# Loading the last expert's down-projection weights into a gate-weight buffer that has fallen free

A Trainium2 kernel in raw Bass, reviewed for correctness before it was run.

## The reference

~~~python
import numpy as np
import jax
import jax.numpy as jnp
def _softmax(x, axis=-1):
    return jax.nn.softmax(x, axis=axis)
def _gelu(x):
    return jax.nn.gelu(x, approximate=True)
def _silu(x):
    return jax.nn.silu(x)
def _sigmoid(x):
    return jax.nn.sigmoid(x)
def _layernorm(x, axis=-1, eps=1e-05):
    m = jnp.mean(x, axis=axis, keepdims=True)
    v = jnp.var(x, axis=axis, keepdims=True)
    return (x - m) / jnp.sqrt(v + eps)
def _scatter_add(tgt, idx, src, axis=0):
    return tgt.at[idx].add(src)
def _segment_sum(src, seg, n):
    return jax.ops.segment_sum(src, seg, n)
kernel_name = 'mk_perceiver_d1_seqx_r2_2ac3cc'
def setup_inputs(seed: int=0):
    np.random.seed(seed)
    _w = jnp.asarray
    def _rec_inputs():
        import jax
        import jax.numpy as jnp
        _rk = jax.random.key(seed)
        x = 7.22e-05 + 1 * jax.random.normal(jax.random.fold_in(_rk, 1), (8, 64, 512), jnp.float32)
        _lenS = 64 - jax.random.randint(jax.random.fold_in(_rk, 7), (8,), 0, max(1, 64 // 4) + 1, jnp.int32)
        _lenS2 = 512 - jax.random.randint(jax.random.fold_in(_rk, 8), (8,), 0, max(1, 512 // 4) + 1, jnp.int32)
        _ctx_1024P = jax.random.normal(jax.random.fold_in(_rk, 11), (8, 16, 512), jnp.float32)
        _ctx_1024c = jax.random.dirichlet(jax.random.fold_in(_rk, 511), 0.3 * jnp.ones((16,), jnp.float32), (8, 512))
        _ctx_1024t = jnp.einsum('bsk,bkd->bsd', _ctx_1024c, _ctx_1024P)
        _ctx_1024t = _ctx_1024t * jax.lax.rsqrt(jnp.mean(jnp.square(_ctx_1024t)) + 1e-12) * 0.953939
        ctx_1024 = 4.13588e-05 + 0.999923 * (_ctx_1024t + 0.3 * jax.random.normal(jax.random.fold_in(_rk, 611), (8, 512, 512), jnp.float32))
        return (x, ctx_1024)
    x, ctx_1024 = _rec_inputs()
    def _L0_xattn_setup():
        import jax, jax.numpy as jnp
        import numpy as np
        B, S, D, H = (4, 1024, 512, 16)
        HD = D // H
        key = jax.random.key(seed)
        ks = jax.random.split(key, 11)
        s = 1.0 / np.sqrt(D)
        return {'q': jax.random.normal(ks[0], (B, S, D), jnp.float32), 'k': jax.random.normal(ks[1], (B, S, D), jnp.float32), 'v': jax.random.normal(ks[2], (B, S, D), jnp.float32), 'Wq': jax.random.normal(ks[3], (D, D), jnp.float32) * s, 'bq': jnp.zeros((D,), jnp.float32), 'Wk': jax.random.normal(ks[4], (D, D), jnp.float32) * s, 'bk': jnp.zeros((D,), jnp.float32), 'Wv': jax.random.normal(ks[5], (D, D), jnp.float32) * s, 'bv': jnp.zeros((D,), jnp.float32), 'Wo': jax.random.normal(ks[6], (D, D), jnp.float32) * s, 'bo': jnp.zeros((D,), jnp.float32)}
    _L0_xattn_all = _L0_xattn_setup()
    _L0_xattn_in = {k: v for k, v in _L0_xattn_all.items() if k in ('Wq', 'bq', 'Wk', 'bk', 'Wv', 'bv', 'Wo', 'bo')}
    del _L0_xattn_all
    def _L0_attn_setup():
        import jax, jax.numpy as jnp
        import numpy as np
        DIM = 512
        HEADS = 16
        HEAD_DIM = DIM // HEADS
        FEAT = 128
        B, N = (4, 2048)
        def _elu1(x):
            return jnp.where(x > 0, x + 1.0, jnp.exp(x))
        key = jax.random.key(seed)
        k_x, k_qkv, k_proj, k_wo, k_bo = jax.random.split(key, 5)
        x = jax.random.normal(k_x, (B, N, DIM), dtype=jnp.float32)
        w_qkv = jax.random.normal(k_qkv, (DIM, 3 * DIM), dtype=jnp.float32) * (1.0 / np.sqrt(DIM))
        proj_matrix = jax.random.normal(k_proj, (HEADS, HEAD_DIM, FEAT), dtype=jnp.float32) * (1.0 / np.sqrt(HEAD_DIM))
        w_out = jax.random.normal(k_wo, (DIM, DIM), dtype=jnp.float32) * (1.0 / np.sqrt(DIM))
        b_out = jax.random.normal(k_bo, (DIM,), dtype=jnp.float32) * 0.01
        return {'x': x, 'w_qkv': w_qkv, 'proj_matrix': proj_matrix, 'w_out': w_out, 'b_out': b_out}
    _L0_attn_all = _L0_attn_setup()
    _L0_attn_in = {k: v for k, v in _L0_attn_all.items() if k in ('w_qkv', 'proj_matrix', 'w_out', 'b_out')}
    del _L0_attn_all
    def _L0_ffn_setup():
        import jax, jax.numpy as jnp
        import numpy as np
        B, S, D = (4, 2048, 512)
        E, F_EXP = (16, 1024)
        F_C = 2.0
        F_SH = 1024
        key = jax.random.key(seed)
        ks = jax.random.split(key, 8)
        s = 0.02
        return {'hidden_states': jax.random.normal(ks[0], (B, S, D), jnp.float32), 'gate_w': jax.random.normal(ks[1], (E, D), jnp.float32) * s, 'Wg': jax.random.normal(ks[2], (E, F_EXP, D), jnp.float32) * s, 'Wu': jax.random.normal(ks[3], (E, F_EXP, D), jnp.float32) * s, 'Wd': jax.random.normal(ks[4], (E, D, F_EXP), jnp.float32) * s, 'Ws_g': jax.random.normal(ks[5], (F_SH, D), jnp.float32) * s, 'Ws_u': jax.random.normal(ks[6], (F_SH, D), jnp.float32) * s, 'Ws_d': jax.random.normal(ks[7], (D, F_SH), jnp.float32) * s}
    _L0_ffn_all = _L0_ffn_setup()
    _L0_ffn_in = {k: v for k, v in _L0_ffn_all.items() if k in ('gate_w', 'Wg', 'Wu', 'Wd', 'Ws_g', 'Ws_u', 'Ws_d')}
    del _L0_ffn_all
    return {'x': x, 'ctx_1024': ctx_1024, 'L0_xattn_Wq': _L0_xattn_in['Wq'], 'L0_xattn_bq': _L0_xattn_in['bq'], 'L0_xattn_Wk': _L0_xattn_in['Wk'], 'L0_xattn_bk': _L0_xattn_in['bk'], 'L0_xattn_Wv': _L0_xattn_in['Wv'], 'L0_xattn_bv': _L0_xattn_in['bv'], 'L0_xattn_Wo': _L0_xattn_in['Wo'], 'L0_xattn_bo': _L0_xattn_in['bo'], 'L0_attn_w_qkv': _L0_attn_in['w_qkv'], 'L0_attn_proj_matrix': _L0_attn_in['proj_matrix'], 'L0_attn_w_out': _L0_attn_in['w_out'], 'L0_attn_b_out': _L0_attn_in['b_out'], 'L0_ffn_gate_w': _L0_ffn_in['gate_w'], 'L0_ffn_Wg': _L0_ffn_in['Wg'], 'L0_ffn_Wu': _L0_ffn_in['Wu'], 'L0_ffn_Wd': _L0_ffn_in['Wd'], 'L0_ffn_Ws_g': _L0_ffn_in['Ws_g'], 'L0_ffn_Ws_u': _L0_ffn_in['Ws_u'], 'L0_ffn_Ws_d': _L0_ffn_in['Ws_d']}
def reference(x, ctx_1024, L0_xattn_Wq, L0_xattn_bq, L0_xattn_Wk, L0_xattn_bk, L0_xattn_Wv, L0_xattn_bv, L0_xattn_Wo, L0_xattn_bo, L0_attn_w_qkv, L0_attn_proj_matrix, L0_attn_w_out, L0_attn_b_out, L0_ffn_gate_w, L0_ffn_Wg, L0_ffn_Wu, L0_ffn_Wd, L0_ffn_Ws_g, L0_ffn_Ws_u, L0_ffn_Ws_d):
    import jax
    import jax.numpy as jnp
    def _L0_xattn_ref(q, k, v, Wq, bq, Wk, bk, Wv, bv, Wo, bo):
        import jax, jax.numpy as jnp
        import numpy as np
        B, S, D, H = (4, 1024, 512, 16)
        HD = D // H
        b, n, _ = q.shape
        qh = (q @ Wq + bq).reshape(b, n, H, HD)
        kh = (k @ Wk + bk).reshape(b, k.shape[1], H, HD)
        vh = (v @ Wv + bv).reshape(b, v.shape[1], H, HD)
        scale = 1.0 / np.sqrt(HD)
        scores = jnp.einsum('blhe,bshe->bhls', qh, kh)
        attn = jax.nn.softmax(scale * scores, axis=-1)
        out = jnp.einsum('bhls,bshd->blhd', attn, vh)
        out = out.reshape(b, n, H * HD)
        return out @ Wo + bo
    def _L0_attn_ref(x, w_qkv, proj_matrix, w_out, b_out):
        import jax, jax.numpy as jnp
        import numpy as np
        DIM = 512
        HEADS = 16
        HEAD_DIM = DIM // HEADS
        FEAT = 128
        B, N = (4, 2048)
        def _elu1(x):
            return jnp.where(x > 0, x + 1.0, jnp.exp(x))
        b, n, d = x.shape
        h, hd = (HEADS, HEAD_DIM)
        qkv = x @ w_qkv
        q, k, v = jnp.split(qkv, 3, axis=-1)
        to_heads = lambda t: t.reshape(b, n, h, hd).transpose(0, 2, 1, 3)
        q, k, v = (to_heads(q), to_heads(k), to_heads(v))
        q_proj = _elu1(jnp.einsum('bhnd,hdf->bhnf', q, proj_matrix))
        k_proj = _elu1(jnp.einsum('bhnd,hdf->bhnf', k, proj_matrix))
        kv = jnp.einsum('bhnf,bhnd->bhfd', k_proj, v)
        attn = jnp.einsum('bhnf,bhfd->bhnd', q_proj, kv)
        k_sum = k_proj.sum(axis=2)
        z = 1.0 / (jnp.einsum('bhnf,bhf->bhn', q_proj, k_sum) + 1e-08)
        attn = attn * z[..., None]
        out = attn.transpose(0, 2, 1, 3).reshape(b, n, d)
        return out @ w_out + b_out
    def _L0_ffn_ref(hidden_states, gate_w, Wg, Wu, Wd, Ws_g, Ws_u, Ws_d):
        import jax, jax.numpy as jnp
        import numpy as np
        B, S, D = (4, 2048, 512)
        E, F_EXP = (16, 1024)
        F_C = 2.0
        F_SH = 1024
        b, s, d = hidden_states.shape
        e = gate_w.shape[0]
        cap = int(s * F_C / e)
        logits = jnp.einsum('bsd,ed->bse', hidden_states, gate_w)
        scores = jax.nn.softmax(logits, axis=-1).transpose(0, 2, 1)
        topk_w, topk_idx = jax.lax.top_k(scores, cap)
        x_tok = jnp.take_along_axis(hidden_states[:, None, :, :], topk_idx[..., None], axis=2)
        g = jnp.einsum('becd,efd->becf', x_tok, Wg)
        u = jnp.einsum('becd,efd->becf', x_tok, Wu)
        h = jax.nn.gelu(g, approximate=False) * u
        eo = jnp.einsum('becf,edf->becd', h, Wd) * topk_w[..., None]
        offs = (jnp.arange(b) * s)[:, None, None]
        flat_idx = (topk_idx + offs).reshape(-1)
        flat = jnp.zeros((b * s, d), hidden_states.dtype)
        flat = flat.at[flat_idx].add(eo.reshape(-1, d))
        out = flat.reshape(b, s, d)
        gs = jnp.einsum('bsd,fd->bsf', hidden_states, Ws_g)
        us = jnp.einsum('bsd,fd->bsf', hidden_states, Ws_u)
        shared = jnp.einsum('bsf,df->bsd', jax.nn.gelu(gs, approximate=False) * us, Ws_d)
        return out + shared
    x = x + _L0_xattn_ref(_layernorm(x, axis=-1), ctx_1024, ctx_1024, L0_xattn_Wq, L0_xattn_bq, L0_xattn_Wk, L0_xattn_bk, L0_xattn_Wv, L0_xattn_bv, L0_xattn_Wo, L0_xattn_bo)
    x = x + _L0_attn_ref(_layernorm(x, axis=-1), L0_attn_w_qkv, L0_attn_proj_matrix, L0_attn_w_out, L0_attn_b_out)
    x = x + _L0_ffn_ref(_layernorm(x, axis=-1), L0_ffn_gate_w, L0_ffn_Wg, L0_ffn_Wu, L0_ffn_Wd, L0_ffn_Ws_g, L0_ffn_Ws_u, L0_ffn_Ws_d)
    return x
_drawn_inputs = setup_inputs
def setup_inputs(seed=0):
    import zlib
    import numpy as np
    out = dict(_drawn_inputs(seed))
    spreads = {'L0_xattn_bq': (0.0, 0.374),
     'L0_xattn_bk': (0.0, 2.0),
     'L0_xattn_bv': (0.0, 0.1),
     'L0_xattn_bo': (0.0, 0.1)}
    factors = {'L0_attn_proj_matrix': 8.0,
     'L0_attn_b_out': 7.081,
     'L0_ffn_gate_w': 4.957,
     'L0_ffn_Wg': 4.212,
     'L0_ffn_Wu': 4.054,
     'L0_ffn_Wd': 4.096,
     'L0_ffn_Ws_g': 2.765,
     'L0_ffn_Ws_u': 2.709}
    for name, (base, spread) in spreads.items():
        noise = np.random.default_rng([zlib.crc32(name.encode()), seed]).standard_normal(out[name].shape)
        drawn = base * np.exp(spread * noise) if base else spread * noise
        out[name] = jnp.asarray(drawn.astype(out[name].dtype))
    for name, factor in factors.items():
        out[name] = (out[name] * factor).astype(out[name].dtype)
    return out
~~~

## The kernel before

This version passed the check below.

Parts that the change does not touch are left out, as marked.

~~~python
from contextlib import ExitStack
import numpy as np
import concourse.bass as bass
from concourse import mybir
F32 = mybir.dt.float32
F32R = mybir.dt.float32r
U32 = mybir.dt.uint32
ALU = mybir.AluOpType
ACT = mybir.ActivationFunctionType
AX = mybir.AxisListType
P = 128
B, L, S, D = 8, 64, 512, 512
H, HD, FEAT = 16, 32, 128
E, CAP, FF = 16, 8, 1024
TOK = B * L
NT = TOK // P
KT = D // P
NS = S // P
NF = FF // P
HPT = P // HD
PAIRS = H // 2
SLOTS = B * CAP
KVW = 48
LGW = 32
EPS = 1e-5
BANK = 512
def perceiver_block(nc, x_d, ctx_d, wq_d, bq_d, wk_d, bk_d, wv_d, bv_d, wo_d, bo_d, wqkv_d, proj_d,
                    wout_d, bout_d, gate_d, wg_d, wu_d, wd_d, wsg_d, wsu_d, wsd_d, out_d):
    main = ExitStack()
    with main:
        def sb(stack, name, shape, dt=F32):
            return stack.enter_context(nc.sbuf_tensor(name, shape, dt))
        def sem(name):
            return main.enter_context(nc.semaphore(name))
# ... lines 35 to 120 left out
        def qkv_cols(part):
            if part < 4:
                return slice(0, KT), slice(D + P * part, D + P * (part + 1))
            if part < 8:
                return slice(part - 4, part - 3), slice(2 * D, 3 * D)
            return slice(0, KT), slice(P * (part - 8), P * (part - 7))
        moe = ExitStack()
        first = ExitStack()
        ws_g_lo = sb(first, "ws_g_lo", [P, KT, FF], F32R)
        ws_u_lo = sb(first, "ws_u_lo", [P, KT, FF], F32R)
        first.close()
        ws_g = sb(moe, "ws_g", [P, KT, FF])
        ws_u = sb(moe, "ws_u", [P, KT, FF])
        w_u0 = sb(moe, "w_u0", [P, KT, FF])
        w_d = sb(moe, "w_d", [P, NF, D])
        first = ExitStack()
        ws_d_lo = sb(first, "ws_d_lo", [P, NF, D], F32R)
        first.close()
        ws_d = sb(moe, "ws_d", [P, NF, D])
        x_slot = sb(moe, "x_slot", [P, KT, E, SLOTS])
        router = ExitStack()
        gate = sb(router, "gate", [P, KT, LGW])
        router.close()
        router = ExitStack()
        gate_lo = sb(router, "gate_lo", [P, KT, LGW], F32R)
        gate_hi = sb(router, "gate_hi", [P, KT, LGW], F32R)
        router.close()
        eo = sb(moe, "eo", [P, D])
        give = sb(moe, "give", [P, B, L])
        route = ExitStack()
        xn_moe = sb(route, "xn_moe", [P, NT, D])
        pick = sb(route, "pick", [P, E, SLOTS])
        spread_i = sb(route, "spread_i", [P, E, SLOTS])
        route.close()
        eo_slot = sb(moe, "eo_slot", [P, B, D])
        first = ExitStack()
        hid_lo = sb(first, "hid_lo", [P, 2, BANK], F32R)
        first.close()
        hid = sb(moe, "hid", [P, 2, BANK])
        top = ExitStack()
        top_w = sb(top, "top_w", [E, B, CAP])
        top_i = sb(top, "top_i", [E, B, CAP], U32)
        top_f = sb(top, "top_f", [E, B, CAP])
        top.close()
        give_last = sb(moe, "give_last", [P, NT, P])
        give_last_T = eo[:].rearrange("p (t h s) -> p t h s", t=NT, h=2)
        late = ExitStack()
        spread_w = sb(late, "spread_w", [P, E, SLOTS])
        late.close()
        first = ExitStack()
        hid_hi = sb(first, "hid_hi", [P, 2, BANK], F32R)
        first.close()
        hid_T = sb(moe, "hid_T", [P, 2, KT, P])
        pick_w = spread_i[:].rearrange("p e s -> p (e s)").rearrange("p (b e c) -> p b e c", b=B, e=E)
        logit = sb(moe, "logit", [P, NT, E])
        lmax = sb(moe, "lmax", [P, NT])
        lsum = sb(moe, "lsum", [P, NT])
        linv = sb(moe, "linv", [P, NT])
        w_g0 = sb(moe, "w_g0", [P, KT, FF])
        w_g1 = sb(moe, "w_g1", [P, KT, FF])
        w_u1 = sb(moe, "w_u1", [P, KT, FF])
        xn_lo_moe = sb(moe, "xn_lo_moe", [P, KT, TOK], F32R)
        ws_g_hi = sb(moe, "ws_g_hi", [P, KT, P], F32R)
        ws_u_hi = sb(moe, "ws_u_hi", [P, KT, P], F32R)
        ws_d_hi = sb(moe, "ws_d_hi", [P, D], F32R)
        w_g, w_u = (w_g0, w_g1), (w_u0, w_u1)
        score_T = give[:].rearrange("p b l -> p (b l)")[0:E]
        moe.close()
        ps = main.enter_context(nc.psum_tensor("ps", [P, 8, BANK], F32))
        def bank(n):
            return ps[:, n, :]
        x_in, wq_in, wv_in, bias_in = (sem(f"{n}_in") for n in ("x", "wq", "wv", "bias"))
        wk_in = [sem(f"wk_in{dt}") for dt in range(KT)]
        ctx0_in = [sem(f"ctx0_in{dt}") for dt in range(KT)]
        ctx_in, wqkv_in, wo_in, wout_in, rows_in = (sem(f"{n}_in") for n in ("ctx", "wqkv", "wo", "wout", "rows"))
        proj_in, gate_in = sem("proj_in"), sem("gate_in")
        wg_in, wu_in = ([sem(f"{n}_in{i}") for i in range(2)] for n in ("wg", "wu"))
        wd_in = sem("wd_in")
        ws_hi_done, ws_split, hid_hi_done, hid_split = sem("ws_hi_done"), sem("ws_split"), sem("hid_hi_done"), sem("hid_split")
        gate_hi_done, gate_split = sem("gate_hi_done"), sem("gate_split")
        wsg_in, wsu_in, wsd_in = sem("wsg_in"), sem("wsu_in"), sem("wsd_in")
        consts = sem("consts")
        chain = sem("dve_chain")
        stats_done, std_done, xn_done = sem("stats_done"), sem("std_done"), sem("xn_done")
        xnT_ps = sem("xnT_ps")
        w_hi, w_split, wv_split, wq_split = sem("w_hi"), sem("w_split"), sem("wv_split"), sem("wq_split")
        ctx_hi_done, ctx_split = sem("ctx_hi_done"), sem("ctx_split")
        k_ps, k_done, v_ps, v_done = sem("k_ps"), sem("k_done"), sem("v_ps"), sem("v_done")
        q_ps, q_done, bias_scaled = sem("q_ps"), sem("q_done"), sem("bias_scaled")
        score_ps, max_done, exp_done, inv_done, prob_done = (
            sem("score_ps"), sem("max_done"), sem("exp_done"), sem("inv_done"), sem("prob_done"))
        pT_ps = sem("pT_ps")
        pT_done = [sem("pT_done_act"), sem("pT_done_dve")]
        o_ps, o_done = sem("o_ps"), sem("o_done")
        xbias_done, res_ps, x_done = sem("xbias_done"), sem("res_ps"), sem("x_done")
        qkv_hi_done, qkv_lo_dve, qkv_lo_pool = sem("qkv_hi_done"), sem("qkv_lo_dve"), sem("qkv_lo_pool")
        xn_hi_done, xn_split = sem("xn_hi_done"), sem("xn_split")
        qkv_ps, high_done, qkv_act, qkv_dve = sem("qkv_ps"), sem("high_done"), sem("qkv_act"), sem("qkv_dve")
        proj_hi_done, proj_split = sem("proj_hi_done"), sem("proj_split")
        vbd_zero = sem("vbd_zero")
        feat_ps, fexp_done, frelu_done, feat_done = (
            sem("feat_ps"), sem("fexp_done"), sem("frelu_done"), sem("feat_done"))
        kv_ps, kv_done, att_ps, att_done = sem("kv_ps"), [sem("kv_done_act"), sem("kv_done_dve")], sem("att_ps"), sem("att_done")
        attT_ps, attT_act, attT_dve = sem("attT_ps"), sem("attT_act"), sem("attT_dve")
        logit_ps, lsub_done, lexp_done, score_done = (
            sem("logit_ps"), sem("lsub_done"), sem("lexp_done"), sem("score_done"))
        scoreT_ps, spread_done, pick_ps, pick_done = (
            sem("scoreT_ps"), sem("spread_done"), sem("pick_ps"), sem("pick_done"))
        slot_ps, slot_done = sem("slot_ps"), sem("slot_done")
        give_ps, give_done, last_T_done = sem("give_ps"), sem("give_done"), sem("last_T_done")
        last_done = [sem("last_done_act"), sem("last_done_dve")]
        g_ps, u_ps, gelu_done, hid_done = sem("g_ps"), sem("u_ps"), sem("gelu_done"), sem("hid_done")
        hidT_ps, hidT_done, down_ps, half_done, eo_done = (
            sem("hidT_ps"), sem("hidT_done"), sem("down_ps"), sem("half_done"), sem("eo_done"))
        eo_sent = [sem(f"eo_sent{i}") for i in range(2)]
        sx_done = sem("sx_done")
        y_ps, y_done, out_sent = sem("y_ps"), sem("y_done"), sem("out_sent")
        PROJ, TRANS, AV = (0, 1), ((2, 3), (5, 6)), 4
        SCORE = (5, 6, 7, 2, 5, 6, 7, 3)
        GROUP = PAIRS // 2
        FIRST_K = 4
        EARLY_V = 2
        LN_BANK, RES_BANK = (2, 4, 0), (0, 4)
        ATT_BANK = (0, 1, 2, 7)
        LIN_ORDER = [("p", 8, 0), ("k", 0, 0), ("k", 0, 1), ("p", 9, 0), ("k", 0, 2), ("k", 0, 3), ("p", 10, 0), ("p", 11, 0)]
# ... lines 246 to 250 left out
        def act_relus(u):
            return u % 2 == 0 or u >= NT * KT
        for t in range(NT):
            LIN_ORDER += [("q", 2 + t // 2, 2 * t % 4), ("q", 2 + t // 2, 2 * t % 4 + 1), ("att", 0, t)]
        LIN_ORDER += [("att", 1, t) for t in range(NT)]
        QKV_BY = [("dve",)] * 4 + [("act", "dve")] * 4 + [("dve",)] * 4
        SHARED = [("s", i) for i in range(NF)]
        ITEMS, REST = SHARED[:1], SHARED[1:]
        for e in range(E):
            ITEMS.append(("e", e))
            if e % 2 and REST:
                ITEMS.append(REST.pop(0))
        AT = {item: n for n, item in enumerate(ITEMS)}
        LAST = len(ITEMS) - 1
        Y_BANK = [n for n in range(8) if n not in (2 * (LAST % 2), 2 * (LAST % 2) + 1, 4 + LAST % 2, 6 + LAST % 2)]
        def eo_rows(e):
            halves = slice(0, SLOTS), slice(SLOTS, P)
            return halves[e % 2], halves[1 - e % 2]
        def is_expert(n):
            return ITEMS[n][0] == "e"
        def shared_before(n):
            return sum(item[0] == "s" for item in ITEMS[:n])
        def experts_upto(n):
            return n + 1 - shared_before(n + 1)
        def downs_upto(n):
            return experts_upto(n) + NT * shared_before(n + 1)
        def shared_down_bank(n, t):
            return (4, 6)[t % 2] + n % 2
        def qkv_bank(n):
            return n % 4 if n < 8 else n - 4
        def qkv_count(n, who):
            return sum(who in by for by in QKV_BY[:n + 1])
        block = main.enter_context(nc.Block())
        @block.sync
        def _(sp):
            for dt in range(KT):
                sp.dma_start(wk_raw[:, dt], wk_d[:, dt]).then_inc(wk_in[dt], 16)
                sp.dma_start(ctx_raw[:, dt], ctx_d[0, :, dt]).then_inc(ctx0_in[dt], 16)
            for tile, src in ((bias_k, bk_d), (bias_q, bq_d), (bias_v, bv_d)):
                sp.dma_start(tile[:], src).then_inc(bias_in, 16)
            sp.dma_start(x[:], x_d.rearrange("(t p) d -> p t d", p=P)).then_inc(x_in, 16)
            sp.dma_start(wv_raw[:], wv_d).then_inc(wv_in, 16)
            sp.dma_start(wq_raw[:], wq_d).then_inc(wq_in, 16)
            sp.dma_start(bo_rows[:], bo_d.partition_broadcast(P)).then_inc(rows_in, 16)
            with sp.Fori(1, B) as b:
                sp.wait_ge(ctx_split, b + KT - 1)
                sp.dma_start(ctx_raw[:], ctx_d[b]).then_inc(ctx_in, 16)
            sp.dma_start(w_o[:], wo_d).then_inc(wo_in, 16)
            sp.dma_start(w_qkv[:], wqkv_d).then_inc(wqkv_in, 16)
            sp.wait_ge(x_done, NT)
            sp.dma_start(bout_rows[:], bout_d.partition_broadcast(P)).then_inc(rows_in, 16)
            for q in range(4):
                sp.dma_start(proj_twice[HD * q:HD * (q + 1)], proj_d[q % 2]).then_inc(proj_in, 16)
            sp.dma_start(w_out[:], wout_d).then_inc(wout_in, 16)
            sp.wait_ge(xbias_done, 2 * NT)
            sp.dma_start(gate[:], gate_d).then_inc(gate_in, 16)
            sp.wait_ge(qkv_lo_dve, KT)
            sp.wait_ge(qkv_lo_pool, 2 * KT)
            sp.dma_start(ws_g[:], wsg_d).then_inc(wsg_in, 16)
            sp.wait_ge(kv_ps, NT * KT)
            sp.dma_start(ws_u[:], wsu_d).then_inc(wsu_in, 16)
            sp.dma_start(w_u0[:], wu_d[0]).then_inc(wu_in[0], 16)
            sp.dma_start(w_d[:], wd_d[0]).then_inc(wd_in, 16)
            sp.dma_start(ws_d[:], wsd_d).then_inc(wsd_in, 16)
            sp.wait_ge(att_done, 2 * NT)
            sp.dma_start(w_g0[:], wg_d[0]).then_inc(wg_in[0], 16)
            def expert_load(kind, e):
                tiles, src, arrived, used = {"g": (w_g, wg_d, wg_in, g_ps), "u": (w_u, wu_d, wu_in, u_ps)}[kind]
                if e >= 2:
                    sp.wait_ge(used, AT["e", e - 2] + 1)
                sp.dma_start(tiles[e % 2][:], src[e]).then_inc(arrived[e % 2], 16)
            def down_load(e):
                sp.wait_ge(down_ps, downs_upto(AT["e", e - 1]))
                sp.dma_start(w_d[:], wd_d[e]).then_inc(wd_in, 16)
            expert_load("g", 1)
            expert_load("u", 1)
            for e in range(2, E):
                expert_load("g", e)
                expert_load("u", e)
                down_load(e - 1)
            down_load(E - 1)
            for t in range(NT):
                sp.wait_ge(y_done, t + 1)
                sp.dma_start(out_d[P * t:P * (t + 1), :], x[:, t, :]).then_inc(out_sent, 16)
            sp.wait_ge(out_sent, 16 * NT)
        @block.gpsimd
        def _(pool):
            pool.memset(ident[:], 0.0).then_inc(consts, 1)
            pool.memset(ones[:], 1.0).then_inc(consts, 1)
            pool.memset(head_mask[:], 0.0).then_inc(consts, 1)
            pool.iota(iota_p[:], [[0, 1]], base=0, channel_multiplier=1,
                      allow_small_or_imprecise_dtypes=True).then_inc(consts, 1)
            pool.wait_ge(consts, 4)
            for hh in range(HPT):
                pool.memset(head_mask[HD * hh:HD * (hh + 1), hh % 2:hh % 2 + 1], 1.0).then_inc(consts, 1)
            pool.wait_ge(consts, 4 + HPT)
            pool.affine_select(out=ident[:], in_=ident[:], compare_op=ALU.not_equal, fill=1.0, base=0,
                               pattern=[[-1, P]], channel_multiplier=1).then_inc(consts, 1)
            def add_row_bias(i, row_bias):
                pool.wait_ge(xn_done, NT * (i + 1))
                for t in range(NT):
                    pool.tensor_tensor(x[:, t, :], x[:, t, :], row_bias[:], ALU.add).then_inc(xbias_done, 1)
            for dt in range(KT):
                pool.wait_ge(w_hi, KT + dt + 1)
                pool.tensor_tensor(wv_lo[:, dt], wv_raw[:, dt], wv_hi[:, dt].bitcast(F32), ALU.subtract).then_inc(wv_split, 1)
            for dt in range(KT):
                pool.wait_ge(w_hi, 2 * KT + dt + 1)
                pool.tensor_tensor(wq_lo[:, dt], wq_raw[:, dt], wq_hi[:, dt].bitcast(F32), ALU.subtract).then_inc(wq_split, 1)
            pool.wait_ge(rows_in, 16)
            add_row_bias(0, bo_rows)
            pool.wait_ge(xn_done, 2 * NT)
            pool.memset(v_bd[:], 0.0).then_inc(vbd_zero, 1)
            pool.wait_ge(vbd_zero, 1)
            for par in range(2):
                rows = slice(L * par, L * (par + 1))
                pool.memset(v_bd[rows, :, :, par, HD:HD + 1], 1.0).then_inc(vbd_zero, 1)
            pool.wait_ge(vbd_zero, 3)
            for part in range(4, 12):
                tiles, cols = qkv_cols(part)
                pool.wait_ge(qkv_hi_done, part + 1)
                pool.tensor_tensor(wqkv_lo[:, tiles, cols], w_qkv[:, tiles, cols],
                                   wqkv_hi[:, tiles, cols].bitcast(F32), ALU.subtract).then_inc(qkv_lo_pool, 1)
            pool.wait_ge(rows_in, 32)
            add_row_bias(1, bout_rows)
            pool.wait_ge(xn_done, 3 * NT)
            pool.memset(spread_i[:], 0.0).then_inc(consts, 1)
            pool.memset(spread_w[:], 0.0).then_inc(consts, 1)
            pool.wait_ge(logit_ps, 1)
            pool.memset(eo[:], 0.0).then_inc(consts, 1)
        @block.scalar
        def _(act):
# ... lines 382 to 401 left out
            def k_out(b, ht, first=False):
                act.wait_ge(k_ps, b * KT + ht + 1)
                act.activation(k_T[:, ht, :], bank(FIRST_K + ht if first else PROJ[ht % 2]), ACT.Identity,
                               bias=bias_k[:, ht:ht + 1], scale=1.0).then_inc(k_done, 1)
            def q_out(ht):
# ... lines 407 to 508 left out
            def shared_col(i):
                return slice(P * i, P * (i + 1))
            def shared_high_gu(i):
                if i:
                    act.wait_ge(g_ps, AT["s", i - 1] + 1)
                    act.wait_ge(u_ps, AT["s", i - 1] + 1)
                act.copy(ws_g_hi[:], ws_g[:, :, shared_col(i)]).then_inc(ws_hi_done, 1)
                act.copy(ws_u_hi[:], ws_u[:, :, shared_col(i)]).then_inc(ws_hi_done, 1)
            def shared_high_d(i):
                if i:
                    act.wait_ge(down_ps, downs_upto(AT["s", i - 1]))
                act.copy(ws_d_hi[:], ws_d[:, i, :]).then_inc(ws_hi_done, 1)
            act.wait_ge(gate_in, 16)
# ... lines 522 to 532 left out
            def item_gelu(n):
                act.wait_ge(g_ps, n + 1)
                act.activation(hid[:, n % 2, :], bank(2 * (n % 2)), ACT.Gelu).then_inc(gelu_done, 1)
            def send(n):
                if not is_expert(n):
                    return
                e = ITEMS[n][1]
                act.wait_ge(eo_done, e + 1)
                for b in range(B):
                    act.dma_start(eo_slot[CAP * e:CAP * (e + 1), b, :],
                                  eo[SLOTS * (e % 2) + CAP * b:SLOTS * (e % 2) + CAP * (b + 1), :]).then_inc(eo_sent[e % 2], 16)
            def item_out(n):
                if is_expert(n):
                    act.wait_ge(hidT_ps, experts_upto(n))
                    act.copy(hid_T[:, n % 2].rearrange("p j c -> p (j c)"), bank(4 + n % 2)).then_inc(hidT_done, 1)
                else:
                    act.wait_ge(hid_done, n + 1)
                    act.copy(hid_hi[:, n % 2, :], hid[:, n % 2, :]).then_inc(hid_hi_done, 1)
                if 0 < n < LAST:
                    send(n - 1)
                if n == LAST:
                    act.wait_ge(down_ps, downs_upto(n))
                    act.copy(hid[0:64, n % 2, :], ps[0:64, 6 + n % 2, :]).then_inc(last_done[0], 1)
                elif is_expert(n):
                    e = ITEMS[n][1]
                    act.wait_ge(down_ps, downs_upto(n))
                    if e >= 2:
                        act.wait_ge(eo_sent[e % 2], 16 * B * (e // 2))
# ... lines 561 to 571 left out
            for n in range(2, LAST):
                item_gelu(n)
                after = ITEMS[n - 2]
                split_next = after[0] == "s" and after[1] + 1 < NF
                if split_next:
# ... lines 577 to 585 left out
        def _(dve):
# ... lines 587 to 719 left out
            for kind, i, r in LIN_ORDER:
                if kind in "kq":
                    dve.wait_ge(fexp_done, u + 1)
                    dst = k_feat[i % 2][:, r, :] if kind == "k" else q_feat[:, 4 * i + r, :]
                    if kind == "k" and i >= 2:
                        dve.wait_ge(kv_ps, NT * (i - 1))
                    if act_relus(u):
                        dve.wait_ge(frelu_done, sum(act_relus(v) for v in range(u + 1)))
                        dve.scalar_tensor_tensor(out=dst, in0=exps[:, u % 3, :], scalar=1.0,
                                                 in1=relus[:, u % 3, :], op0=ALU.min,
                                                 op1=ALU.add).then_inc(feat_done, 1)
                    else:
                        link(dve.tensor_scalar(exps[:, u % 3, :], exps[:, u % 3, :], 1.0, None, ALU.min))
                        dve.scalar_tensor_tensor(out=dst, in0=bank(u % 3), scalar=0.0, in1=exps[:, u % 3, :],
# ... lines 734 to 737 left out
                elif kind == "kv":
# ... lines 739 to 742 left out
                    w += 1
                else:
                    dve.wait_ge(att_ps, a + 1)
                    first = 3 + 2 * (a % 2)
# ... lines 747 to 778 left out
            def over_experts(v):
                return v[:].unsqueeze(2).to_broadcast([P, NT, E])
            def item_hidden(n):
                dve.wait_ge(gelu_done, n + 1)
# ... lines 783 to 789 left out
            def item_sum(n):
                kind, i = ITEMS[n][:2]
                if kind == "s":
                    if shared_before(n):
                        dve.wait_ge(sx_done, NT * shared_before(n))
                    for t in range(NT):
                        dve.wait_ge(down_ps, downs_upto(n) - NT + t + 1)
                        dve.tensor_tensor(x[:, t, :], bank(shared_down_bank(n, t)), x[:, t, :], ALU.add).then_inc(sx_done, 1)
                elif n == LAST:
                    dve.wait_ge(down_ps, downs_upto(n))
                    dve.tensor_copy(hid[64:P, n % 2, :], ps[64:P, 6 + n % 2, :]).then_inc(last_done[1], 1)
                else:
                    dve.wait_ge(half_done, i + 1)
                    mine, _ = eo_rows(i)
# ... lines 804 to 861 left out
            for n in range(2, LAST):
                if not is_expert(n - 1):
                    hidden_low(n - 1)
                after = ITEMS[n - 2]
                split_next = after[0] == "s" and after[1] + 1 < NF
                if split_next:
# ... lines 868 to 880 left out
        def _(pe):
# ... lines 882 to 889 left out
            def product3(dst, lhs, rhs):
                (l_hi, l_lo), (r_hi, r_lo) = lhs, rhs
                for dt in range(KT):
                    for i, (a, c) in enumerate(((l_hi, r_hi), (l_hi, r_lo), (l_lo, r_hi))):
                        ins = pe.matmul(dst, a(dt), c(dt), start=(dt == 0 and i == 0), stop=(dt == KT - 1 and i == 2))
                return ins
            def first_keys():
                for dt in range(KT):
# ... lines 898 to 906 left out
            def project_k(b, par, tiles=range(KT)):
                pe.wait_ge(ctx_split, b + KT)
                for ht in tiles:
                    if ht >= 2:
                        pe.wait_ge(k_done, b * KT + ht - 1)
                    else:
                        pe.wait_ge(v_done, b * NS + ht - 1)
                    cols = slice(P * ht, P * (ht + 1))
# ... lines 915 to 917 left out
            def project_v(b, par, st, first=False):
                if st >= 2:
                    pe.wait_ge(v_done, b * NS + st - 1)
                elif first:
                    pe.wait_ge(wv_split, KT)
                else:
                    pe.wait_ge(k_done, b * KT + st + 3)
                cols = slice(P * st, P * (st + 1))
# ... lines 926 to 936 left out
            def values_and_scores(b, par, first=False):
                early = EARLY_V if first else 0
                for g in range(2):
                    pe.wait_ge(k_done, b * KT + 2 * g + 2)
                    if g == 0 and first:
                        pe.wait_ge(q_done, KT)
                    elif g == 0:
                        pe.wait_ge(exp_done, b * PAIRS)
                    else:
                        pe.wait_ge(exp_done, b * PAIRS + GROUP - 1)
                    score_group(b, g)
# ... lines 948 to 1023 left out
            def qkv_project(n):
                if 4 <= n < 8:
                    qkv_out(n - 4)
                if n < 4:
                    pe.wait_ge(qkv_lo_dve, n + 1)
                else:
                    pe.wait_ge(qkv_lo_pool, 4 if n < 8 else n - 3)
                w_part = wqkv_hi, wqkv_lo
                xn_part = xn_hi, xn_lo
                for dt in range(KT):
                    if n == 0:
                        pe.wait_ge(xn_split, KT + dt + 1)
                    for i, (wi, xi) in enumerate(((0, 0), (0, 1), (1, 0))):
                        if 4 <= n < 8:
                            a = xn_part[xi][:, dt, P * (n - 4):P * (n - 3)]
                            c = w_part[wi][:, dt, 2 * D:3 * D]
                        else:
                            a, c = w_part[wi][:, dt, qkv_cols(n)[1]], xn_part[xi][:, dt, :]
                        ins = pe.matmul(bank(qkv_bank(n)), a, c, start=(dt == 0 and i == 0), stop=(dt == KT - 1 and i == 2))
# ... lines 1043 to 1046 left out
            for kind, i, r in LIN_ORDER:
                if kind == "p":
                    qkv_project(i)
                elif kind in "kq":
                    if u == 0:
                        pe.wait_ge(proj_split, 2)
                    if u < 3 or (kind, r) == ("q", 0):
                        qkv_out(4 + u if u < 3 else 8 + i)
                    if u >= 3:
                        pe.wait_ge(feat_done, u - 2)
                    if kind == "k":
                        for pr in range(2):
                            for part in range(2):
                                ins = pe.matmul(ps[:, u % 3, 2 * FEAT * pr:2 * FEAT * (pr + 1)],
                                                kl_halves[:, i, pr, P * r:P * (r + 1)],
                                                proj_parts[part][:, 2 * i + pr].rearrange("p h f -> p (h f)"),
                                                start=(part == 0), stop=(part == 1))
                    else:
                        for part in range(2):
                            ins = pe.matmul(bank(u % 3), proj_parts[part][:, 2 * i + r // 2, r % 2, :],
# ... lines 1067 to 1069 left out
                elif kind == "kv":
                    pe.wait_ge(feat_done, 4 * i + r + 1)
                    if w >= 2:
                        pe.wait_ge(kv_done[w % 2], w // 2)
                    else:
                        qkv_out(7 + w)
                    for hh in range(HPT):
# ... lines 1077 to 1080 left out
                    w += 1
                else:
                    for done in kv_done:
                        pe.wait_ge(done, NT * KT // 2)
                    pe.wait_ge(feat_done, 16 + 8 * (i + 1))
                    if a >= 2:
                        pe.wait_ge(att_done, a - 1)
                    for h in range(2 * HPT):
                        ins = pe.matmul(ps[:, 3 + 2 * (a % 2) + h // HPT, 2 * KVW * (h % HPT):2 * KVW * (h % HPT + 1)],
                                        q_feat[:, 8 * i + h, P * r:P * (r + 1)], kv[:, r, 8 * i + h, :],
                                        start=True, stop=True)
                    ins.then_inc(att_ps, 1)
                    a += 1
            pe.wait_ge(feat_done, 32)
            for t in range(NT):
                pe.wait_ge(att_done, NT + t + 1)
                for dt in range(KT):
                    ins = pe.transpose(ps[:, ATT_BANK[dt], P * t:P * (t + 1)], att[:, t, P * dt:P * (dt + 1)], ident[:])
                    if t == NT - 1:
                        ins.then_inc(attT_ps, 1)
            pe.wait_ge(attT_act, 2)
            pe.wait_ge(attT_dve, 2)
            pe.wait_ge(wout_in, 16)
            residual(1, att_T, w_out)
            ln_transpose(2, xn_moe)
            def item_up(n, weights, shared_parts, off, in_, done, steps=range(KT)):
                dst = 2 * (n % 2) + off
                if is_expert(n):
                    e = ITEMS[n][1]
                    pe.wait_ge(in_[e % 2], 16 * (e // 2 + 1))
                    for dt in range(KT):
                        for fh in range(2):
                            ins = pe.matmul(ps[64 * fh:64 * (fh + 1), dst, :], x_slot[:, dt, e, :],
                                            weights[e % 2][:, dt, BANK * fh:BANK * (fh + 1)],
                                            start=(dt == 0), stop=(dt == KT - 1), skip_group_check=True)
                else:
                    i = ITEMS[n][1]
                    hi, lo = shared_parts
                    pe.wait_ge(ws_split, 3 * i + off + 1)
                    for dt in steps:
                        w_hi_part, w_lo_part = hi[:, dt, :], lo[:, dt, P * i:P * (i + 1)]
                        for j, (a, c) in enumerate(((w_hi_part, xn_hi), (w_hi_part, xn_lo_moe), (w_lo_part, xn_hi))):
                            ins = pe.matmul(bank(dst), a, c[:, dt, :], start=(dt == 0 and j == 0),
                                            stop=(dt == KT - 1 and j == 2))
                    if steps[-1] < KT - 1:
                        return
                ins.then_inc(done, 1)
            def item_gate(n, steps=range(KT)):
                item_up(n, w_g, (ws_g_hi, ws_g_lo), 0, wg_in, g_ps, steps)
            def item_value(n):
                item_up(n, w_u, (ws_u_hi, ws_u_lo), 1, wu_in, u_ps)
            def item_transpose(n):
                pe.wait_ge(hid_done, n + 1)
                if not is_expert(n):
                    return
                for j in range(KT):
                    ins = pe.transpose(ps[:, 4 + n % 2, P * j:P * (j + 1)], hid[:, n % 2, P * j:P * (j + 1)], ident[:])
                ins.then_inc(hidT_ps, 1)
            def item_down(n):
                if is_expert(n):
                    pe.wait_ge(hidT_done, experts_upto(n))
                    pe.wait_ge(wd_in, 16 * (ITEMS[n][1] + 1))
                    for j in range(KT):
                        for fh in range(2):
                            ins = pe.matmul(ps[64 * fh:64 * (fh + 1), 6 + n % 2, :],
                                            hid_T[:, n % 2, j, 64 * fh:64 * (fh + 1)], w_d[:, KT * fh + j, :],
                                            start=(j == 0), stop=(j == KT - 1), skip_group_check=True)
                    ins.then_inc(down_ps, 1)
                else:
                    i = ITEMS[n][1]
                    pe.wait_ge(ws_split, 3 * i + 3)
                    pe.wait_ge(hid_split, shared_before(n) + 1)
                    for t in range(NT):
                        if t >= 2:
                            pe.wait_ge(sx_done, NT * shared_before(n) + t - 1)
                        rows = slice(P * t, P * (t + 1))
                        for j, (a, c) in enumerate(((hid_hi, ws_d_hi[:]), (hid_lo, ws_d_hi[:]), (hid_hi, ws_d_lo[:, i, :]))):
                            ins = pe.matmul(bank(shared_down_bank(n, t)), a[:, n % 2, rows], c, start=(j == 0), stop=(j == 2))
                        ins.then_inc(down_ps, 1)
            pe.wait_ge(gate_split, 1)
            pe.wait_ge(xn_split, 3 * KT)
            for t in range(NT):
                toks = slice(P * t, P * (t + 1))
                for dt in range(KT):
                    for j, (a, c) in enumerate(((xn_hi, gate_hi), (xn_hi, gate_lo), (xn_lo_moe, gate_hi))):
                        ins = pe.matmul(ps[:, 6, LGW * t:LGW * (t + 1)], a[:, dt, toks], c[:, dt, :],
                                        start=(dt == 0 and j == 0), stop=(dt == KT - 1 and j == 2))
            ins.then_inc(logit_ps, 1)
            item_gate(0, range(2))
            pe.wait_ge(score_done, 1)
            for t in range(NT):
                ins = pe.transpose(ps[0:E, 7, P * t:P * (t + 1)], logit[:, t, :], ident[:])
            ins.then_inc(scoreT_ps, 1)
            item_gate(0, range(2, KT))
            item_value(0)
            def to_all_rows(src, banks):
                for i in range(2):
                    pe.matmul(bank(banks[i]), ones[:], src[:].rearrange("p e s -> p (e s)")[:, BANK * i:BANK * (i + 1)],
                              start=True, stop=True).then_inc(pick_ps, 1)
            pe.wait_ge(spread_done, 1)
            to_all_rows(spread_i, (4, 5))
            pe.wait_ge(pick_done, 2)
            for g in range(2 * KT):
                if g >= 2:
                    pe.wait_ge(slot_done, g - 1)
                for i in range(2):
                    t = 2 * (g % 2) + i
                    ins = pe.matmul(ps[:, 5 + 2 * (g % 2), 256 * i:256 * (i + 1)], xn_moe[:, t, P * (g // 2):P * (g // 2 + 1)],
                                    pick[:, :, 2 * CAP * t:2 * CAP * (t + 1)], start=True, stop=True)
                ins.then_inc(slot_ps, 1)
            pe.wait_ge(slot_done, 2 * KT)
            item_gate(1)
            pe.wait_ge(spread_done, 2)
            to_all_rows(spread_w, (6, 4))
            item_value(1)
            pe.wait_ge(pick_done, 4)
            for b in range(B):
                ins = pe.transpose(ps[:, 5 + 2 * (b // 4), P * (b % 4):P * (b % 4 + 1)],
                                   pick_w[:, b].rearrange("p e c -> p (e c)"), ident[:])
                if b % 4 == 3:
                    ins.then_inc(give_ps, 1)
            item_down(0)
            pe.wait_ge(last_T_done, NT)
# ... lines 1204 to 1231 left out
def rows_first(w, tiles):
    return np.ascontiguousarray(w.reshape(*w.shape[:-2], tiles, P, w.shape[-1]).swapaxes(-3, -2))
def kernel(**inputs):
    import concourse.bacc as bacc
# ... lines 1236 to 1263 left out
    args = [nc.dram_tensor(f"in_{k}", v.shape, mybir.dt.from_np(v.dtype), kind="ExternalInput").ap() for k, v in arrays.items()]
    out = nc.dram_tensor("out", (TOK, D), F32, kind="ExternalOutput").ap()
    perceiver_block(nc, *args, out)
    r = run_bass_kernel_spmd(nc, [{f"in_{k}": v for k, v in arrays.items()}], core_ids=[0])
    return r.results[0]["out"].reshape(B, L, D)
~~~

## The change

The single `w_d` buffer makes each expert's down weights wait until the previous expert's down projection has finished, and for the last expert that wait lies on the kernel's tail. After expert 14's gate matmuls, `w_g0` has no further use, and it holds as many elements per partition as `w_d`. The change views it as `w_d_last`, sends expert 15's down weights there as soon as `g_ps` shows expert 14's gate is done, and has the down matmuls pick their operand with `down_weights(e)`. The transfer should then overlap the last experts' compute.

~~~diff
--- before.py
+++ after.py
@@ -183,8 +183,11 @@
         ws_g_hi = sb(moe, "ws_g_hi", [P, KT, P], F32R)
         ws_u_hi = sb(moe, "ws_u_hi", [P, KT, P], F32R)
         ws_d_hi = sb(moe, "ws_d_hi", [P, D], F32R)
         w_g, w_u = (w_g0, w_g1), (w_u0, w_u1)
+        w_d_last = w_g0[:].rearrange("p k f -> p (k f)").rearrange("p (n d) -> p n d", d=D)
+        def down_weights(e):
+            return w_d_last if e == E - 1 else w_d
         score_T = give[:].rearrange("p b l -> p (b l)")[0:E]
         moe.close()
         ps = main.enter_context(nc.psum_tensor("ps", [P, 8, BANK], F32))
         def bank(n):
@@ -319,10 +322,13 @@
                 if e >= 2:
                     sp.wait_ge(used, AT["e", e - 2] + 1)
                 sp.dma_start(tiles[e % 2][:], src[e]).then_inc(arrived[e % 2], 16)
             def down_load(e):
-                sp.wait_ge(down_ps, downs_upto(AT["e", e - 1]))
-                sp.dma_start(w_d[:], wd_d[e]).then_inc(wd_in, 16)
+                if e == E - 1:
+                    sp.wait_ge(g_ps, AT["e", e - 1] + 1)
+                else:
+                    sp.wait_ge(down_ps, downs_upto(AT["e", e - 1]))
+                sp.dma_start(down_weights(e)[:], wd_d[e]).then_inc(wd_in, 16)
             expert_load("g", 1)
             expert_load("u", 1)
             for e in range(2, E):
                 expert_load("g", e)
@@ -1138,13 +1144,14 @@
                 ins.then_inc(hidT_ps, 1)
             def item_down(n):
                 if is_expert(n):
                     pe.wait_ge(hidT_done, experts_upto(n))
-                    pe.wait_ge(wd_in, 16 * (ITEMS[n][1] + 1))
+                    e = ITEMS[n][1]
+                    pe.wait_ge(wd_in, 16 * (e + 1))
                     for j in range(KT):
                         for fh in range(2):
                             ins = pe.matmul(ps[64 * fh:64 * (fh + 1), 6 + n % 2, :],
-                                            hid_T[:, n % 2, j, 64 * fh:64 * (fh + 1)], w_d[:, KT * fh + j, :],
+                                            hid_T[:, n % 2, j, 64 * fh:64 * (fh + 1)], down_weights(e)[:, KT * fh + j, :],
                                             start=(j == 0), stop=(j == KT - 1), skip_group_check=True)
                     ins.then_inc(down_ps, 1)
                 else:
                     i = ITEMS[n][1]
~~~

## The check

The check is the build for the chip, then a run in the instruction-level simulator with its race detector on. The run must end, and the outputs must be finite and agree with the reference within bounds. The ways it can end:

A. it passes
B. a data race: two accesses to the same memory (SBUF, PSUM or DRAM) that nothing orders, a PSUM bank conflict among them
C. a semaphore race: a wait that different increments can meet, or an increment or clear that is not ordered with a wait and can change what the wait sees
D. deadlock or hang: instructions wait on each other for ever, whether the build finds the cycle, the simulator stops, or the run times out
E. NaN or inf turns up in an output or on the way
F. wrong values: finite, but they differ from the reference by more than the check allows
G. a read of memory that was never written or still holds another tile's data, or an access out of bounds
H. the build refuses the kernel: no space, an operand or instruction that the hardware rules do not allow, or a check of the builder such as low-precision accumulation
I. the chip stops the program with an error

## The review, before the run

**Shape and indexing.** `w_g0` is [128, 4, 1024] and `w_d` is [128, 8, 512]; both hold 4096 fp32 per partition. The two rearranges give a contiguous `p n d` view. `down_weights(e)[:, KT * fh + j, :]` indexes 0 to 7 in either tile. Dtypes match and no SBUF is added. Safe.

**Reuse of `w_g0`.** Expert e uses `w_g[e % 2]`, so expert 14 is the last reader of `w_g0` and expert 15 uses `w_g1`.
- The items are s0, e0, e1, s1, e2, e3, s2, …, e12, e13, s7, e14, e15. Hence `AT["e", 13]` is 20, `AT["e", 14]` is 22 and `LAST` is 23.
- `item_gate` adds one to `g_ps` per item. The split call on item 0 returns early, so it also counts once.
- `sp.wait_ge(g_ps, AT["e", e - 1] + 1)` therefore waits for 23, which means item 22's gate matmuls have finished reading `w_g0`.
- The earlier load into `w_g0` was awaited by that gate through `wg_in[0]`. WAR and WAW are ordered.

**Reuse of `w_d`.** Load 14 still waits for `downs_upto(20)`, so expert 13's reads are finished. Nothing writes `w_d` after that. Safe.

**Deadlock.** Item 22's gate needs g14, which SP queued earlier. Neither that gate nor anything before it needs load 15. Safe.

**The semaphore `wd_in`.** This place deserves the least trust. All sixteen down loads share it, and PE waits for `16 * (e + 1)`. Before the change, each load waited on `down_ps` for the previous expert's down projection. That projection had itself waited for the previous load, so only one load was ever in flight and each threshold had one meaning.

The change removes that chain for the last load:
- SP issues load 14 after `down_ps` shows expert 13 is done. At that moment `wd_in` is 16·14 = 224.
- SP's next wait is `g_ps >= 23`. Expert 14's gate reads `w_g0` and `x_slot` and never waits on `wd_in`, so this wait says nothing about load 14 having landed.
- SP then issues load 15, which also does `.then_inc(wd_in, 16)`. Up to 32 increments are now outstanding above 224.
- PE reaches `item_down(22)`, which necessarily follows `item_gate(22)`, and waits for `wd_in >= 240`. For example, 10 increments from load 14 and 6 from load 15 satisfy it while part of `w_d` is still expert 13's.

Both DMAs being on SP's queue does not help. The Trainium skill's DMA page ("DMA: Bandwidth & Descriptors") says that completion is not FIFO per issuing engine, that a DMA's 16 counts come from engines finishing independently, and that two in-flight DMAs on one semaphore can satisfy a threshold early. It asks for one semaphore per in-flight slot.

Timing gives no protection. Load 14 is 2 MiB, several microseconds, and can queue behind g15 and u15; expert 14's gate is only eight matmuls. A detector based on ordering should object even if load 14 happens to finish first.

The rest of the kernel keeps to this rule: `wk_in[dt]` and `ctx0_in[dt]` are separate per tile, and `wg_in`, `wu_in` and `eo_sent` are split by parity. `out_sent` is shared, but only its full total is awaited. The final wait for 256 on `wd_in` is likewise unambiguous, so the ambiguous one is expert 14's wait for 240.

**PSUM and numerics.** Banks, start and stop flags and `down_ps` counts are unchanged. With correct ordering the values would be the same. Stale rows in `w_d` would be finite, so no NaN is expected.

A dedicated semaphore for the last load, or making SP wait for `wd_in >= 240` before issuing it, would close the gap.

Chances: A 9%, B 6%, C 81%, D 1%, E 0.5%, F 1%, G 0.5%, H 1%, I 0%.

Forecast: C

## The result

The version failed with a semaphore race.

~~~text
SemaphoreRace: PE (I-5790) waits for semaphore $123 wd_in >= 240, which can be met by SP (I-188) (incremented it to 240) and also by SP (I-190) (incremented it to 256): on hardware the wait may pass after either.
~~~

## The repair

A later version passed the same check. Against the failing version:

~~~diff
--- before.py
+++ after.py
@@ -192,19 +192,19 @@
         ps = main.enter_context(nc.psum_tensor("ps", [P, 8, BANK], F32))
         def bank(n):
             return ps[:, n, :]
         x_in, wq_in, wv_in, bias_in = (sem(f"{n}_in") for n in ("x", "wq", "wv", "bias"))
         wk_in = [sem(f"wk_in{dt}") for dt in range(KT)]
         ctx0_in = [sem(f"ctx0_in{dt}") for dt in range(KT)]
         ctx_in, wqkv_in, wo_in, wout_in, rows_in = (sem(f"{n}_in") for n in ("ctx", "wqkv", "wo", "wout", "rows"))
         proj_in, gate_in = sem("proj_in"), sem("gate_in")
         wg_in, wu_in = ([sem(f"{n}_in{i}") for i in range(2)] for n in ("wg", "wu"))
-        wd_in = sem("wd_in")
+        wd_in, wd_last_in = sem("wd_in"), sem("wd_last_in")
         ws_hi_done, ws_split, hid_hi_done, hid_split = sem("ws_hi_done"), sem("ws_split"), sem("hid_hi_done"), sem("hid_split")
         gate_hi_done, gate_split = sem("gate_hi_done"), sem("gate_split")
         wsg_in, wsu_in, wsd_in = sem("wsg_in"), sem("wsu_in"), sem("wsd_in")
         consts = sem("consts")
         chain = sem("dve_chain")
         stats_done, std_done, xn_done = sem("stats_done"), sem("std_done"), sem("xn_done")
         xnT_ps = sem("xnT_ps")
         w_hi, w_split, wv_split, wq_split = sem("w_hi"), sem("w_split"), sem("wv_split"), sem("wq_split")
         ctx_hi_done, ctx_split = sem("ctx_hi_done"), sem("ctx_split")
@@ -321,19 +321,19 @@
                 tiles, src, arrived, used = {"g": (w_g, wg_d, wg_in, g_ps), "u": (w_u, wu_d, wu_in, u_ps)}[kind]
                 if e >= 2:
                     sp.wait_ge(used, AT["e", e - 2] + 1)
                 sp.dma_start(tiles[e % 2][:], src[e]).then_inc(arrived[e % 2], 16)
             def down_load(e):
                 if e == E - 1:
                     sp.wait_ge(g_ps, AT["e", e - 1] + 1)
                 else:
                     sp.wait_ge(down_ps, downs_upto(AT["e", e - 1]))
-                sp.dma_start(down_weights(e)[:], wd_d[e]).then_inc(wd_in, 16)
+                sp.dma_start(down_weights(e)[:], wd_d[e]).then_inc(wd_last_in if e == E - 1 else wd_in, 16)
             expert_load("g", 1)
             expert_load("u", 1)
             for e in range(2, E):
                 expert_load("g", e)
                 expert_load("u", e)
                 down_load(e - 1)
             down_load(E - 1)
             for t in range(NT):
                 sp.wait_ge(y_done, t + 1)
@@ -1140,19 +1140,22 @@
                 if not is_expert(n):
                     return
                 for j in range(KT):
                     ins = pe.transpose(ps[:, 4 + n % 2, P * j:P * (j + 1)], hid[:, n % 2, P * j:P * (j + 1)], ident[:])
                 ins.then_inc(hidT_ps, 1)
             def item_down(n):
                 if is_expert(n):
                     pe.wait_ge(hidT_done, experts_upto(n))
                     e = ITEMS[n][1]
-                    pe.wait_ge(wd_in, 16 * (e + 1))
+                    if e == E - 1:
+                        pe.wait_ge(wd_last_in, 16)
+                    else:
+                        pe.wait_ge(wd_in, 16 * (e + 1))
                     for j in range(KT):
                         for fh in range(2):
                             ins = pe.matmul(ps[64 * fh:64 * (fh + 1), 6 + n % 2, :],
                                             hid_T[:, n % 2, j, 64 * fh:64 * (fh + 1)], down_weights(e)[:, KT * fh + j, :],
                                             start=(j == 0), stop=(j == KT - 1), skip_group_check=True)
                     ins.then_inc(down_ps, 1)
                 else:
                     i = ITEMS[n][1]
                     pe.wait_ge(ws_split, 3 * i + 3)
~~~

## Which parts matter

Each of these was run through the same check:

- only the part of the repair at lines 201 to 201 (from `wd_in = sem("wd_in")`) of the failing version: failed with a semaphore race, as before
- the repair without its part at lines 330 to 330 (from `sp.dma_start(down_weights(e)[:], wd_d[e]).then_inc(wd_in, 16)`) of the failing version: failed with a semaphore race, as before
- the repair without its part at lines 1149 to 1149 (from `pe.wait_ge(wd_in, 16 * (e + 1))`) of the failing version: deadlocked ("DeadlockException: Deadlock detected! / simulate(): machine quiescent with 39 timeline(s) still parked — deadlock: /   core 0 I-1109: parked on SemWait { wait: SyncWait { sync_type: semaphore, id: 211, ant_name: Some("down_ps"), wait_mode: sem_ge_imm, wait_value: Some(48), wait_reg: None }, receive_overhead_ns: 8 }")

## Why

**The fault.** All sixteen down-weight loads increment one semaphore. Expert 0's load does it on its own line, and the others through `sp.dma_start(down_weights(e)[:], wd_d[e]).then_inc(wd_in, 16)`. PE tells them apart only by a threshold, `pe.wait_ge(wd_in, 16 * (e + 1))`. A threshold names one load only if the next load cannot be in flight until the load it counts has landed.

Before the change, `sp.wait_ge(down_ps, downs_upto(AT["e", e - 1]))` kept this true for every load. The down projection it waits for had itself waited on `wd_in` for the previous load, so each load was issued only after the one before it had landed and been used.

**The order of events.**
- Expert 13 is item 20 and expert 14 is item 22. Load 14 is issued after `down_ps` reaches `downs_upto(20)`, which is 14 + 4·7 = 42. PE has by then passed `wd_in >= 224`.
- For expert 15 the change makes SP wait on `sp.wait_ge(g_ps, AT["e", e - 1] + 1)`, that is `g_ps >= 23`. Expert 14's gate matmuls wait on `wg_in[0]`, not on `wd_in`, so this wait does not show that load 14 has landed.
- Load 15 then also adds 16 to `wd_in`. Meanwhile `item_down(22)` waits for 16·15 = 240.
- Nothing orders load 15 after that wait: beyond what SP had already waited for to issue load 14, its issue needs only the gate of item 22, which the down projection of item 22 itself depends on.

This is the tool's message: `wd_in >= 240` can be met by I-188, which brings it to 240, and by I-190, which brings it to 256. By the same count these are load 14 and load 15.

**What the repair does.** Load 15 increments `wd_last_in`, and PE waits for `wd_last_in` at 16 before expert 15's down projection. `wd_in` now ends at 240 and carries only loads 0 to 14, which are still chained through `down_ps`. The wait for 240 therefore means that load 14 has fully landed. This is a cure, since the early transfer stays and each wait has one meaning.

**What the part runs decide.**
- Declaring the semaphore alone fails with the same kind of race, because nothing uses it. The declaration is needed only for the name to exist.
- Leaving out the increment part also fails with a semaphore race, since load 15 still increments `wd_in`.
- Leaving out the wait part deadlocks. In code order PE's `pe.wait_ge(wd_in, 16 * (e + 1))` stands before the expert 15 matmuls that bring `down_ps` to 16 + 4·8 = 48. It wants 256, and `wd_in` stops at 240. The printed waiter on `down_ps` 48 is therefore starved by PE, which is never released.

So the increment and the wait must move together. The view `w_d_last`, `down_weights(e)` and the `g_ps` wait are unchanged in the passing version and are not at fault.

**Not settled.** The runs do not show whether the failing version would have computed wrong values. Keeping `wd_in` and making SP wait for 240 before load 15 should also remove the ambiguity (not run).

## On a chip

Yes, it could do harm: PE could start expert 14's down projection while part of `w_d` still held expert 13's weights, giving finite but wrong outputs. This rests on the Trainium skill's page "DMA: Bandwidth & Descriptors", which says that DMAs from one issuing engine need not complete in order and reports stale reads on trn2 when two in-flight DMAs shared a semaphore. No chip run of this kernel is shown, so how often it would happen is unknown.

## The review in hindsight

The review forecast the right letter and named the exact wait. The deciding step was asking what the new SP wait proves about the previous load: "Expert 14's gate reads `w_g0` and `x_slot` and never waits on `wd_in`, so this wait says nothing about load 14 having landed." With 224 as the starting value it then found that the wait for 240 could draw on two loads, which is what the tool reports.

It also kept apart two questions that are easy to merge. `g_ps >= 23` is a sound proof that `w_g0` may be overwritten, and the passing version keeps it. It is no proof about `wd_in`.

The first repair it offered, a dedicated semaphore for the last load, is the one that passed. Its second, an SP wait for 240, was not run.

One sentence is wider than what was listed for it: "The rest of the kernel keeps to this rule" rests on a handful of semaphores, while others with several loads, such as `bias_in`, are not traced there. The passing repair shows no further race, so nothing came of it.

## What to carry to other kernels

When a load is moved earlier by replacing the wait in front of it, check two things: that the new wait frees the destination buffer, and that the old wait was not also keeping the loads on a shared semaphore one at a time. For each threshold on a DMA semaphore, list every load that may be in flight while the wait is open; if a later load can add to the count before the counted loads have landed, give it its own semaphore or make its issuer wait for the counted loads first. Move the increment and the matching wait together: here moving only the wait left the race, and moving only the increment deadlocked.
